# A change to a kernel

A Trainium2 kernel in raw Bass. Each change is traced through the code before it is run; then its result is given, and at the end why.

## The inputs

From the reference program:

~~~python
kernel_name = 'mk_gnn_preln_d2_gnn_r8_460af6'
~~~

The reference program's inputs, by name, type and shape:

~~~text
x: float32 [1250, 512]
src: int32 [21250]
dst: int32 [21250]
node_vec1: float32 [1250, 1]
L0_gnn_f_w1: float32 [64, 16]
L0_gnn_f_b1: float32 [16]
L0_gnn_f_w2: float32 [16, 16]
L0_gnn_f_b2: float32 [16]
L0_gnn_s1_w: float32 [4, 16, 512]
L0_gnn_s1_b: float32 [4, 512]
L0_gnn_b1_w: float32 [4, 16, 512]
L0_gnn_b1_b: float32 [4, 512]
L0_gnn_wq: float32 [4, 512, 512]
L0_gnn_bq: float32 [4, 512]
L0_gnn_wk: float32 [4, 512, 512]
L0_gnn_bk: float32 [4, 512]
L0_gnn_wv: float32 [4, 512, 512]
L0_gnn_bv: float32 [4, 512]
L0_gnn_wo: float32 [4, 512, 512]
L0_gnn_bo: float32 [4, 512]
L0_gnn_s2_w: float32 [4, 16, 512]
L0_gnn_s2_b: float32 [4, 512]
L0_gnn_b2_w: float32 [4, 16, 512]
L0_gnn_b2_b: float32 [4, 512]
L0_gnn_m_w1: float32 [4, 512, 512]
L0_gnn_m_b1: float32 [4, 512]
L0_gnn_m_w2: float32 [4, 512, 512]
L0_gnn_m_b2: float32 [4, 512]
L1_gnn_W1: float32 [512, 512]
L1_gnn_b1: float32 [512]
L1_gnn_W2: float32 [512, 512]
L1_gnn_b2: float32 [512]
~~~

## The kernel

This version passes the check below. Parts that the changes do not touch are left out, as marked.

~~~python
from contextlib import ExitStack
import concourse.bass as bass
from concourse import mybir
ALU = mybir.AluOpType
ACT = mybir.ActivationFunctionType
F32 = mybir.dt.float32
F32R = mybir.dt.float32r
F16 = mybir.dt.float16
BF16 = mybir.dt.bfloat16
I32 = mybir.dt.int32
AX_X = mybir.AxisListType.X
N = 1250
D = 512
E = 21250
L = 4
H = 4
# ... lines 17 to 19 left out
T = 125
NT = N // T
W = 2 * T
NC = NT // 2
KD = D // 128
# ... lines 25 to 28 left out
UNITS = 2 * H
EPS = 1e-5
SCALE = DH ** -0.5
BIG = 1e38
FLOOR = 1e30
MAGIC = 1.5 * 2.0 ** 23
# ... lines 35 to 41 stand in the diff
    counts_dram = nc.dram_tensor("counts_scratch", [N, N], F32, kind="Internal").ap()
    q_dram = nc.dram_tensor("q_scratch", [NC, 128, KD * W], F32, kind="Internal").ap()
    bias_dram = nc.dram_tensor("edge_bias_scratch", [N, N], F32, kind="Internal").ap()
    with ExitStack() as ctx:
        at = [(nc.sbuf_base + 31) // 32 * 32]
        def place(name, shape, dt, where):
            return nc.alloc_sbuf_tensor_at(name, shape, dt, offset=where)
        def region(nbytes):
            start = at[0]
            at[0] += (nbytes + 31) // 32 * 32
            assert at[0] <= nc.sbuf_usable_end, at[0]
            return start
        def sb(name, shape, dt=F32):
            n = 1
            for k in shape[1:]:
                n *= k
            return place(name, shape, dt, region(n * (2 if dt in (F16, BF16) else 4)))
        def sem(name):
            return ctx.enter_context(nc.semaphore(name))
        z = sb("z", [T, NT, D])
        r_kv = region(2 * 4 * KD * N + 2 * 4 * NT * D)
        kT = place("kT", [128, 2, KD, N], F32R, r_kv)
        V = place("V", [T, 2, NT, D], F32R, r_kv + 2 * 4 * KD * N)
        pbuf = sb("pbuf", [T, 2 * N])
# ... lines 66 to 89 stand in the diff
        ident = sb("ident", [128, 128])
        cols = sb("cols", [128, 3 * L * KD + KD])
        eps = sb("eps", [T, 1])
        stats = sb("stats", [T, 2, 6])
        mv = sb("mv", [T, 2, 2])
        lnv = sb("lnv", [T, 2])
        r0 = sb("r0", [T, 2])
        nt_a = sb("nt_a", [T, 2])
        nt_b = sb("nt_b", [T, 2])
        nt_c = sb("nt_c", [T, 2])
        rstd = sb("rstd", [T, 2])
        ztmp = sb("ztmp", [T, 2, D])
        nmx = sb("nmx", [T, 2])
        den = sb("den", [T, 2])
        dmx = sb("dmx", [T, 2])
        rden = sb("rden", [T, 2])
# ... lines 106 to 110 left out
        def packer(start, end):
            cur = [start]
            def pack(name, shape, dt=F32):
# ... lines 114 to 119 left out
                return place(name, shape, dt, here)
            return pack
        kv_end = r_kv + 2 * 4 * (KD * N + NT * D)
        late = packer(r_kv, kv_end)
        counts = late("counts", [T, NT, N])
# ... lines 125 to 131 stand in the diff
        early = packer(r_kv, kv_end)
        early2 = packer(r_bt, r_bt + 2 * 4 * N)
        embT = early2("embT", [2 * NFREQ, N])
        h1T = early("h1T", [C, N])
        oh_src = early("oh_src", [T, QUAD, N], BF16)
        oh_dst = early("oh_dst", [T, QUAD, T + 1], BF16)
        iota16 = early("iota16", [T, N], F16)
        iota_i = early("iota_i", [T, N], I32)
        zeros16 = early("zeros16", [T, D], BF16)
# ... lines 141 to 143 left out
        nb = early("nb", [2 * NFREQ, N])
        ph = early("ph", [2 * NFREQ, N])
# ... lines 146 to 151 left out
        ct = pbuf[:, 0:N]
# ... lines 153 to 168 left out
        ps = ctx.enter_context(nc.psum_tensor("ps", [128, 8, 512], F32))
        psf = ps[:, :, :].rearrange("p b n -> p (b n)")
        ps_S = psf[0:T, 0:N]
        ps_sb = ps[0:T, 0:4, :].rearrange("p (u a) n -> p u a n", u=2)
        ps_T = ps[:, 3:6, :]
        ps_yT = ps[:, 4:6, :]
        ps_q = ps[:, 6:8, :]
        s = {}
        for name in ("x_ld edge_ld small_ld brow_ld ident consts edge_f edge_t edgeT brow_t cols emb_u emb_r emb_f emb emb_h "
                     "h1 cond_mm condT rm rel cand cand_t red red_t tab prefix tabi onehot oh_used ct_mm ct ct_deg ct_t ct_e "
# ... lines 179 to 185 stand in the diff
        block = ctx.enter_context(nc.Block())
        def rows(ap2):
            return ((0, LOW_ROWS), (LOW_ROWS, T))
        def settled(eng):
            eng.sem_inc(s["settled"], 1)
        @block.sync
        def _(sp):
# ... lines 193 to 196 left out
            sp.dma_start(nb[:, :], node_vec1.rearrange("n a -> a n").to_broadcast([2 * NFREQ, N])).then_inc(s["small_ld"], 16)
# ... lines 198 to 201 left out
            for i, b in enumerate((bq, bk, m_b1)):
                sp.dma_start(brow[i * L * KD:(i + 1) * L * KD, :], b.rearrange("l (k p) -> (l k) p", p=128)).then_inc(s["brow_ld"], 16)
            sp.dma_start(brow[3 * L * KD:3 * L * KD + KD, :], g_b1.rearrange("(k p) -> k p", p=128)).then_inc(s["brow_ld"], 16)
            for t in range(NT):
                sp.dma_start(z[:, t, :], x[t * T:(t + 1) * T, :]).then_inc(s["x_ld"], 16)
            def load_w(slot, w, name):
                sp.dma_start(slot, w.rearrange("(k p) n -> p k n", p=128)).then_inc(s[name], 16)
            def lay(w, l):
# ... lines 210 to 219 stand in the diff
                    sp.dma_start(lnw[q:q + C, 0, :], lay(sw, l)).then_inc(s["ldLN"], 16)
                    sp.dma_start(lnw[q + C:q + C + 1, 0, :], row(sbias, l)).then_inc(s["ldLN"], 16)
                    sp.dma_start(lnw[q:q + C, 1, :], lay(bw, l)).then_inc(s["ldLN"], 16)
                    sp.dma_start(lnw[q + C:q + C + 1, 1, :], row(bbias, l)).then_inc(s["ldLN"], 16)
            def load_o(l):
# ... lines 225 to 232 stand in the diff
                    start = g * W + u * T + a
                    view = bias_dram[bass.ds(start, b - a), :] if not isinstance(g, int) else bias_dram[start:start + b - a, :]
                    sp.dma_start(bt[a:b, u, :], view).then_inc(s[f"st{u}"], 16)
# ... lines 236 to 244 stand in the diff
            with sp.Fori(0, NT) as t:
                sp.wait_ge(s["bdone"], t + 1)
# ... lines 247 to 258 stand in the diff
                sp.wait_ge(s["lnS"], 2 * l + 1)
                settled(sp)
                load_ln(l, s2_w, s2_b, b2_w, b2_b)
                with sp.Fori(0, NC - 1) as g:
                    G = l * NC + g
                    sp.wait_ge(s["qg"], AHEAD + H * (G + 1))
                    sp.dma_start(qc_flat, q_view(g + 1)).then_inc(s["q_ld"], 16)
                    for u in range(2):
                        sp.wait_ge(s["ttr"], AHEAD + (UNITS * G + UNITS - 1 + u))
                        load_bias(g + 1, u)
                sp.wait_ge(s["lnS"], 2 * l + 2)
# ... lines 270 to 289 stand in the diff
                    load_o(l + 1)
# ... lines 291 to 296 stand in the diff
            for c in range(NC):
                if c:
                    sp.wait_ge(s["g_xz"], c)
# ... lines 300 to 306 left out
        def _(pool):
            g = nc.gpsimd
            for name in AHEAD_OF:
# ... lines 310 to 314 left out
            g.iota(iota_i[:, :], pattern=[[1, N]], base=0, channel_multiplier=0).then_inc(s["consts"], 1)
# ... lines 316 to 336 left out
            g.memset(lnw[:, :, :], 0.0).then_inc(s["consts"], 1)
            pool.wait_ge(s["consts"], 12)
            g.memset(condS[:, :].bitcast(F32), 0.0).then_inc(s["consts"], 1)
# ... lines 340 to 345 stand in the diff
                g.tensor_scalar(blk_max[:, :, :], cblk[:, :, :], 1.0, None, ALU.max).then_inc(s["bmax"], 1)
                pool.wait_ge(s["bst_out"], AHEAD + t * 16)
                settled(pool)
# ... lines 349 to 352 left out
            def split_ln(i):
                pool.wait_ge(s["ldLN"], 192 * (i + 1))
                pool.wait_ge(s["sb"], AHEAD + NC * i)
                settled(pool)
                g.tensor_copy(lnS[:, :, :], lnw[:, :, :]).then_inc(s["lnhi"], 1)
                pool.wait_ge(s["lnhi"], i + 1)
                settled(pool)
                q = slice(32, 32 + C + 1)
                g.tensor_tensor(lnS[q, :, :], lnw[q, :, :], lnS[q, :, :].bitcast(F32), ALU.subtract).then_inc(s["lnS"], 1)
                pool.wait_ge(s["lnS"], i + 1)
                settled(pool)
            def cond_chunk(f, c):
                pool.wait_ge(s["sb"], AHEAD + f)
                settled(pool)
                g.tensor_copy(condc[:, :], condS[:, bass.ds(c * W, W)].bitcast(F32)).then_inc(s["condc"], 1)
            def q_head(G, h):
                pool.wait_ge(s["q_ld"], 16 * (G + 1))
                settled(pool)
                g.tensor_copy(qg[:, 0, h, :], qc[:, h, :]).then_inc(s["qgh"], 1)
                pool.wait_ge(s["qgh"], H * G + h + 1)
                settled(pool)
                g.tensor_tensor(qg[:, 1, h, :], qc[:, h, :], qg[:, 0, h, :].bitcast(F32), ALU.subtract).then_inc(s["qg"], 1)
# ... lines 375 to 381 stand in the diff
                    g.tensor_copy(vh, ztmp[:, u, :]).then_inc(s["vhi"], 1)
                    pool.wait_ge(s["vhi"], i + 1)
                    g.tensor_tensor(vl, ztmp[:, u, :], vh.bitcast(F32), ALU.subtract).then_inc(s["v_e"], 1)
            pool.wait_ge(s["condS"], 1)
            with pool.Fori(0, L) as l:
                split_ln(2 * l)
                cond_chunk(2 * NC * l, 0)
                with pool.Fori(0, NC - 1) as c:
# ... lines 390 to 395 stand in the diff
                    G = l * NC + g_
                    for h in range(H):
# ... lines 398 to 405 stand in the diff
        def _(act):
            sc = nc.scalar
            act.wait_ge(s["consts"], 14)
            act.wait_ge(s["emb_f"], 1)
            sc.activation(embT[:, :], phr[:, :], ACT.Sin, scale=6.2831850).then_inc(s["emb"], 1)
            act.wait_ge(s["emb_h"], 3)
            act.wait_ge(s["small_ld"], 16 * 5)
            sc.activation(h1T[:, :], psf[0:C, 0:N], ACT.Silu, bias=fb[:, 0:1]).then_inc(s["h1"], 1)
            sc.preload_act_table_set("natural_log_exp_and_others")
            for i, (a, b) in enumerate(COLS):
                act.wait_ge(s["cond_mm"], 3)
                sc.activation(condT[0:C, a:b], psf[0:C, 2048 + a:2048 + b], ACT.Identity, bias=fb[:, 1:2]).then_inc(s["condT"], 1)
            with act.Fori(0, NT) as t:
                act.wait_ge(s["ct_mm"], t + 1)
                act.wait_ge(s["ct_t"], AHEAD + 3 * t)
                act.wait_ge(s["ct_deg"], AHEAD + t)
                sc.activation(ct, ps_S, ACT.Copy).then_inc(s["ct"], 1)
                act.wait_ge(s["cnt_out"], AHEAD + 16 * t)
                for p, (a, b) in enumerate(PIECES):
                    act.wait_ge(s["ct_t"], AHEAD + (t * 3 + p + 1))
                    sc.activation(cblk[:, a:b, :], ps_T[0:T, p, 0:(b - a) * T].rearrange("p (t n) -> p t n", n=T),
                                  ACT.Copy).then_inc(s["ct_e"], 1)
                act.wait_ge(s["bmax"], t + 1)
                sc.activation(blk_ln[:, :, :], blk_max[:, :, :], ACT.Ln).then_inc(s["bln"], 1)
            def rsqrt0(f):
                act.wait_ge(s["stats"], f + 1)
                sc.activation(lnv[:, :], mv[:, :, 1], ACT.Ln, bias=eps[:, :]).then_inc(s["lnv"], 1)
                act.wait_ge(s["lnv"], f + 1)
# ... lines 434 to 457 stand in the diff
                    sc.activation(P[:, u, :], P[:, u, :], ACT.Exp, bias=nmx[:, u:u + 1], scale=-1.0,
                                  accum_out=den[:, u:u + 1]).then_inc(s["exp"], 1)
            def turn_out(U, h, u):
                for i, (a, b) in enumerate(PIECES):
                    act.wait_ge(s["Tp"], AHEAD + 3 * U + i + 1)
                    sc.activation(PT[:, h % 2, 0, a:b, u * T:(u + 1) * T],
                                  ps_T[0:T, i, 0:(b - a) * T].rearrange("p (t n) -> p t n", n=T), ACT.Copy).then_inc(s["Thi"], 1)
            def attn_out(G, h):
                act.wait_ge(s["PV"], H * G + h + 1)
                sc.activation(outTg[:, h, :], ps_q[:, h % 2, 0:W], ACT.Copy).then_inc(s["oT"], 1)
            def attn_group(G, last):
                for k in range(UNITS):
                    h, u = k // 2, k % 2
                    turn_out(UNITS * G + k, h, u)
# ... lines 472 to 478 left out
            F0 = NC
            with act.Fori(0, L) as l:
                f = 2 * NC * l
                rsqrt0(F0 + f)
                with act.Fori(0, NC - 1) as c:
                    yT_out(f + c)
                    rsqrt0(F0 + f + c + 1)
# ... lines 486 to 490 left out
                exp_unit(UNITS * NC * l, 0)
                exp_unit(UNITS * NC * l + 1, 1)
                with act.Fori(0, NC - 1) as g_:
                    attn_group(l * NC + g_, False)
# ... lines 495 to 500 stand in the diff
                    h_out(l, c)
                yT_out(f2 + NC - 1)
                h_out(l, NC - 1)
            fg = 2 * NC * L
            act.wait_ge(s["g_dg"], 1)
            sc.activation(dis_a[:, :], dis_b[:, :], ACT.Ln).then_inc(s["g_dg"], 1)
            act.wait_ge(s["g_dg"], 2)
            sc.activation(dis0[:, :], dis_a[:, :], ACT.Exp, scale=-0.5).then_inc(s["g_dg"], 1)
            for c in range(NC):
                rsqrt0(F0 + fg + c)
                yT_out(fg + c)
            for j in range(KD):
                act.wait_ge(s["g_agd"], j + 1)
                sc.activation(aggT[:, j, :], aggT[:, j, :], ACT.Relu,
                              bias=cols[:, 3 * L * KD + j:3 * L * KD + j + 1]).then_inc(s["g_agT"], 1)
        @block.vector
        def _(dve):
# ... lines 518 to 532 left out
            v.tensor_tensor(phr[:, :], ph[:, :], phr[:, :], ALU.subtract).then_inc(s["emb_f"], 1)
# ... lines 534 to 559 left out
            v.tensor_copy(cols[:, L * KD:], ps[:, 6, L * KD:3 * L * KD + KD]).then_inc(s["cols"], 1)
# ... lines 561 to 587 left out
            v.tensor_tensor(condS[64:64 + C + 1, :], condT[:, :], condS[0:C + 1, :].bitcast(F32), ALU.subtract).then_inc(s["condS"], 1)
            with dve.Fori(0, NT) as t:
# ... lines 590 to 601 left out
                dve.wait_ge(s["ct"], AHEAD + (t + 1))
                v.tensor_reduce(deg[:, bass.ds(t, 1)], ct, AX_X, ALU.add).then_inc(s["ct_deg"], 1)
# ... lines 604 to 615 left out
            def front_norm(f, c):
                dve.wait_ge(s["r0"], f + 1)
                dve.wait_ge(s["stats"], f + 1)
                v.scalar_tensor_tensor(out=nt_a[:, :], in0=mv[:, :, 1], scalar=EPS, in1=r0[:, :], op0=ALU.add,
                                       op1=ALU.mult).then_inc(s["nw"], 1)
                dve.wait_ge(s["nw"], 4 * f + 1)
                v.tensor_tensor(nt_b[:, :], nt_a[:, :], r0[:, :], ALU.mult).then_inc(s["nw"], 1)
                dve.wait_ge(s["nw"], 4 * f + 2)
                v.tensor_scalar(nt_c[:, :], nt_b[:, :], -0.5, 1.5, ALU.mult, ALU.add).then_inc(s["nw"], 1)
                dve.wait_ge(s["nw"], 4 * f + 3)
                v.tensor_tensor(rstd[:, :], nt_c[:, :], r0[:, :], ALU.mult).then_inc(s["nw"], 1)
                dve.wait_ge(s["nw"], 4 * f + 4)
                for u in range(2):
                    e = v.tensor_scalar(xn[:, u, :], tile_of(c, u), mv[:, u, 0:1], rstd[:, u:u + 1], ALU.subtract, ALU.mult)
                e.then_inc(s["xn"], 1)
            def front_mod(f):
                dve.wait_ge(s["sb"], AHEAD + f + 1)
                dve.wait_ge(s["xn"], F0 + f + 1)
                dve.wait_ge(s["yTp"], AHEAD + f)
# ... lines 635 to 642 left out
            F0 = NC
            dve.wait_ge(s["x_ld"], 16 * NT)
            dve.wait_ge(s["ct_t"], AHEAD + 3 * NT)
            for c in range(NC):
                front_stats(c, c)
# ... lines 648 to 656 stand in the diff
                                           op1=ALU.subtract).then_inc(s["k_e"], 1)
            def v_out(l, c):
                dve.wait_ge(s["ldA"], 64 * (l + 1))
                dve.wait_ge(s["v_mm"], l * NC + c + 1)
                dve.wait_ge(s["v_e"], AHEAD + 2 * (l * NC + c))
                for u in range(2):
                    v.tensor_tensor(ztmp[:, u, :], ps_q[0:T, u, :], bvb[:, :], ALU.add).then_inc(s["vt"], 1)
            def score_max(G, U, u, first):
                dve.wait_ge(s["S"], U + 1)
                dve.wait_ge(s[f"st{u}"], 32 * (G + 1))
                if not first:
                    dve.wait_ge(s["Tp"], AHEAD + (3 * (U - 1)))
                settled(dve)
                v.tensor_tensor_reduce(out=P[:, u, :], in0=ps_S, in1=bt[:, u, :], scale=-1.0, scalar=FLOOR,
                                       op0=ALU.add, op1=ALU.min, accum_out=nmx[:, u:u + 1]).then_inc(s["ttr"], 1)
            def normalise(U, u):
                dve.wait_ge(s["exp"], U + 1)
                v.tensor_scalar(dmx[:, u:u + 1], den[:, u:u + 1], 1e-30, None, ALU.max).then_inc(s["dmx"], 1)
                dve.wait_ge(s["dmx"], U + 1)
                v.reciprocal(rden[:, u:u + 1], dmx[:, u:u + 1]).then_inc(s["rden"], 1)
                dve.wait_ge(s["rden"], U + 1)
                v.tensor_scalar(P[:, u, :], P[:, u, :], rden[:, u:u + 1], None, ALU.mult).then_inc(s["P"], 1)
            def turn_low(U, h, u):
                for i, (a, b) in enumerate(PIECES):
                    dve.wait_ge(s["Thi"], 3 * U + i + 1)
                    o = PT[:, h % 2, :, a:b, u * T:(u + 1) * T]
                    v.tensor_tensor(o[:, 1], ps_T[0:T, i, 0:(b - a) * T].rearrange("p (t n) -> p t n", n=T),
                                    o[:, 0].bitcast(F32), ALU.subtract).then_inc(s["Te"], 1)
            def attn_add(l, g_):
                dve.wait_ge(s["ldO"], 32 * (l + 1))
                G = l * NC + g_
                for u in range(2):
                    dve.wait_ge(s["wo_mm"], 2 * G + u + 1)
                    v.tensor_tensor(ztmp[:, u, :], ps_q[0:T, u, :], bob[:, :], ALU.add).then_inc(s["zt"], 1)
                for u in range(2):
                    dve.wait_ge(s["zt"], 2 * G + u + 1)
                    v.tensor_tensor(tile_of(g_, u), tile_of(g_, u), ztmp[:, u, :], ALU.add).then_inc(s["zB"], 1)
            def mlp_add(l, c):
                dve.wait_ge(s["ldM"], 48 * (l + 1))
                a = l * NC + c
                for u in range(2):
                    dve.wait_ge(s["o_mm"], 2 * a + u + 1)
                    v.tensor_tensor(ztmp[:, u, :], ps_q[0:T, u, :], b2b[:, :], ALU.add).then_inc(s["zct"], 1)
                for u in range(2):
                    dve.wait_ge(s["zct"], 2 * a + u + 1)
                    v.tensor_tensor(tile_of(c, u), tile_of(c, u), ztmp[:, u, :], ALU.add).then_inc(s["zC"], 1)
            def attn_chunk(l, g_, last):
                G = l * NC + g_
                for k in range(UNITS):
                    n = k + 2
                    if n < UNITS or not last:
                        score_max(G + n // UNITS, UNITS * G + n, n % 2, False)
                    turn_low(UNITS * G + k, k // 2, k % 2)
                    if n < UNITS or not last:
                        normalise(UNITS * G + n, n % 2)
                attn_add(l, g_)
            dve.wait_ge(s["z0"], NC)
            with dve.Fori(0, L) as l:
                f = 2 * NC * l
                dve.wait_ge(s["zC"], AHEAD + f)
                front_stats(F0 + f, 0)
# ... lines 718 to 728 stand in the diff
                    score_max(l * NC, UNITS * NC * l + u, u, True)
                    normalise(UNITS * NC * l + u, u)
                with dve.Fori(0, NC - 1) as g_:
                    attn_chunk(l, g_, False)
                attn_chunk(l, NC - 1, True)
                dve.wait_ge(s["zB"], AHEAD + f + 2 * NC)
                dve.wait_ge(s["Tp"], AHEAD + 3 * UNITS * NC * (l + 1))
                f2 = 2 * NC * l + NC
# ... lines 737 to 747 stand in the diff
            v.tensor_tensor(dis_a[:, :], dis_b[:, :], dis0[:, :], ALU.mult).then_inc(s["g_dg"], 1)
            dve.wait_ge(s["g_dg"], 4)
            v.tensor_tensor(dis_a[:, :], dis_a[:, :], dis0[:, :], ALU.mult).then_inc(s["g_dg"], 1)
            dve.wait_ge(s["g_dg"], 5)
            v.tensor_scalar(dis_b[:, :], dis_a[:, :], -0.5, 1.5, ALU.mult, ALU.add).then_inc(s["g_dg"], 1)
            dve.wait_ge(s["g_dg"], 6)
            v.tensor_tensor(dis[:, :], dis_b[:, :], dis0[:, :], ALU.mult).then_inc(s["g_dg"], 1)
            dve.wait_ge(s["g_dg"], 7)
            for t in range(NT):
                e = v.tensor_scalar(diags[:, t * T:(t + 1) * T], ident[0:T, 0:T], dis[:, t:t + 1], None, ALU.mult)
            e.then_inc(s["g_diag"], 1)
            dve.wait_ge(s["g_cnt"], 16 * NT)
            for t in range(NT):
                e = v.tensor_tensor(counts[:, t, t * T:(t + 1) * T], counts[:, t, t * T:(t + 1) * T], ident[0:T, 0:T], ALU.add)
            e.then_inc(s["g_A"], 1)
            fg = 2 * NC * L
            dve.wait_ge(s["zC"], AHEAD + fg)
            for c in range(NC):
                dve.wait_ge(s["g_x"], 32 * (c + 1))
                v.tensor_tensor(z[:, 2 * c:2 * c + 2, :], z[:, 2 * c:2 * c + 2, :], xs[:, :, :], ALU.add).then_inc(s["g_xz"], 1)
                dve.wait_ge(s["g_xz"], c + 1)
                front_stats(F0 + fg + c, c)
                front_norm(F0 + fg + c, c)
# ... lines 771 to 776 stand in the diff
                                    ALU.mult).then_inc(s["g_hs"], 1)
            dve.wait_ge(s["g_bc"], 1)
            v.tensor_copy(disb[:, :], psf[:, 0:N]).then_inc(s["g_disb"], 1)
            dve.wait_ge(s["g_disb"], 1)
            for j in range(KD):
                dve.wait_ge(s["g_ag"], j + 1)
                o = 1536 * (j % 2)
                v.tensor_tensor(aggT[:, j, :], psf[:, o:o + N], disb[:, :], ALU.mult).then_inc(s["g_agd"], 1)
            for t in range(NT):
                dve.wait_ge(s["g_hs_mm"], NT + t + 1)
                v.tensor_scalar(hs[:, t, :], ps_q[0:T, t % 2, :], dis[:, t:t + 1], None, ALU.mult).then_inc(s["g_hs"], 1)
# ... lines 788 to 794 left out
        def _(pe):
            mm = nc.tensor.matmul
# ... lines 797 to 814 left out
            for a, b in COLS:
                mm(psf[0:C, a:b], fw1[:, :], embT[:, a:b], start=True, stop=True).then_inc(s["emb_h"], 1)
            pe.wait_ge(s["h1"], 1)
            pe.wait_ge(s["cols"], 1)
            pe.wait_ge(s["tabi"], 1)
            pe.wait_ge(s["edgeT"], 1)
            for a, b in COLS:
                mm(psf[0:C, 2048 + a:2048 + b], fw2[:, :], h1T[:, a:b], start=True, stop=True).then_inc(s["cond_mm"], 1)
            pe.wait_ge(s["consts"], 14)
            pe.wait_ge(s["condT"], 3)
            mm(ps[0:T, 7, :], zeros16[:, 0:T], zeros16[:, :], start=True, stop=True).then_inc(s["oh_used"], QUAD)
            with pe.Fori(0, NT) as t:
                quads = pe.value_load(tab[0:1, bass.ds(t + NT, 1)], min_val=1, max_val=EC // QUAD + 1)
                before = pe.value_load(tab[0:1, bass.ds(t + 2 * NT, 1)], min_val=0, max_val=(EC // QUAD + 1) * NT)
                pe.wait_ge(s["ct"], AHEAD + t)
# ... lines 830 to 842 left out
                pe.wait_ge(s["ct"], AHEAD + t + 1)
                pe.wait_ge(s["ct_e"], AHEAD + 3 * t)
                for p, (a, b) in enumerate(PIECES):
                    for m in range(a, b):
                        e = turn(ps_T[0:T, p, (m - a) * T:(m - a + 1) * T], ct[:, m * T:(m + 1) * T], ident[0:T, 0:T])
                    e.then_inc(s["ct_t"], 1)
            def product(out_, lhs, rhs, start, stop):
                for i, (a, b) in enumerate(((0, 0), (0, 1), (1, 0))):
                    e = mm(out_, lhs(a), rhs(b), start=start and i == 0, stop=stop and i == 2)
                return e
            def scale_bias(f, i):
# ... lines 854 to 856 left out
                for u in range(2):
                    for a in range(2):
                        e = mm(ps_sb[:, u, a, :], condc[:, u * T:(u + 1) * T], lnS[:, a, :], start=True, stop=True)
                e.then_inc(s["sb"], 1)
            def turn_y(f, k_e=None):
                pe.wait_ge(s["y"], AHEAD + f + 1)
                pe.wait_ge(s["yT"], AHEAD + f)
                if k_e is not None:
                    pe.wait_ge(s["k_e"], AHEAD + k_e)
                for k in range(KD):
                    for u in range(2):
# ... lines 868 to 909 stand in the diff
                pe.wait_ge(s["qg"], AHEAD + (H * G + h + 1))
                pe.wait_ge(s["ttr"], AHEAD + U)
                for a, b in COLS:
                    e = product(psf[0:T, a:b], lambda i: qg[:, i, h, u * T:(u + 1) * T], lambda i: kT[:, i, h, a:b], True, True)
                e.then_inc(s["S"], 1)
            def turn_probs(U, u):
                pe.wait_ge(s["P"], U + 1)
                pe.wait_ge(s["Te"], AHEAD + 3 * U)
                for p, (a, b) in enumerate(PIECES):
                    for m in range(a, b):
                        e = turn(ps_T[0:T, p, (m - a) * T:(m - a + 1) * T], P[:, u, m * T:(m + 1) * T], ident[0:T, 0:T])
                    e.then_inc(s["Tp"], 1)
            def attend(G, h, part):
                ms = (range(0, NT // 2), range(NT // 2, NT), range(NT))[part]
                if part != 1:
                    pe.wait_ge(s["Te"], AHEAD + 3 * UNITS * G + 3 * (2 * h + 2))
                    if h < 2:
                        pe.wait_ge(s["zB"], AHEAD + 2 * G)
                    else:
                        pe.wait_ge(s["oT"], H * G + h - 1)
                for m in ms:
                    e = product(ps_q[:, h % 2, 0:W], lambda i: V[:, i, m, h * DH:(h + 1) * DH], lambda i: PT[:, h % 2, i, m, :],
                                m == 0, m == NT - 1)
                if part != 0:
                    e.then_inc(s["PV"], 1)
            def attn_group(l, g_, last):
                G = l * NC + g_
                for k in range(UNITS):
                    n = k + 2
                    if n < UNITS or not last:
                        scores(G + n // UNITS, UNITS * G + n, n % UNITS // 2, n % 2)
                    turn_probs(UNITS * G + k, k % 2)
                    if k >= 2:
                        attend(G, k // 2 - 1, k % 2)
                attend(G, H - 1, 2)
# ... lines 945 to 951 stand in the diff
                pe.wait_ge(s["zC"], AHEAD + 2 * NC * l)
                settled(pe)
                turn_y(2 * NC * l)
                with pe.Fori(0, NC - 1) as c:
                    project(l, c, True)
                project(l, NC - 1, False)
                pe.wait_ge(s["k_e"], AHEAD + KD * NC * (l + 1))
                pe.wait_ge(s["v_e"], AHEAD + 2 * NC * (l + 1))
                for u in range(2):
                    scores(l * NC, UNITS * NC * l + u, 0, u)
                with pe.Fori(0, NC - 1) as g_:
                    attn_group(l, g_, False)
                attn_group(l, NC - 1, True)
                pe.wait_ge(s["ttr"], AHEAD + UNITS * NC * (l + 1))
                pe.wait_ge(s["Te"], AHEAD + 3 * UNITS * NC * (l + 1))
                scale_bias(2 * NC * l + NC, 2 * l + 1)
                turn_y(2 * NC * l + NC)
                pe.wait_ge(s["zB"], AHEAD + 2 * NC * (l + 1))
                settled(pe)
                with pe.Fori(0, NC - 1) as c:
# ... lines 972 to 985 stand in the diff
                e = mm(psf[:, a:b], ones[:, :], diags[:, a:b], start=True, stop=True)
            e.then_inc(s["g_bc"], 1)
# ... lines 988 to 990 left out
            for j in range(KD):
# ... lines 992 to 994 left out
                for a, b in COLS:
                    for m in range(NT):
                        e = mm(psf[:, o + a:o + b], hs[:, m, j * 128:(j + 1) * 128], counts[:, m, a:b],
# ... lines 998 to 1008 stand in the diff
                if t >= 2:
                    pe.wait_ge(s["g_fin"], t - 1)
                for m in range(NT):
                    e = mm(ps[0:T, t % 2, :], counts[:, m, t * T:(t + 1) * T], hs[:, m, :], start=(m == 0), stop=(m == NT - 1))
                e.then_inc(s["g_ft"], 1)
_P = "L0_gnn_"
_INS = ["x", "src", "dst", "node_vec1"] + [_P + n for n in (
    "f_w1 f_b1 f_w2 f_b2 s1_w s1_b b1_w b1_b wq bq wk bk wv bv wo bo s2_w s2_b b2_w b2_b m_w1 m_b1 m_w2 m_b2").split()] + [
# ... lines 1017 to 1032 left out
~~~

## The check

Each version is built for the chip and then run in the instruction-level simulator with its race detector on. The run must end, and the outputs must be finite and agree with the reference within bounds. A version can fail by a data race, a semaphore race, a deadlock, NaN or inf, wrong values, a read of memory that it has not written, or a refusal by the build. The simulator fills memory that was never written with NaN and refuses most reads of bytes that still belong to an earlier tile. The race detector takes semaphore waits and drains, with what follows from them, as order. Queue order serves between TensorE's matmuls and transposes, except in the row-tile case below; on another engine it does not order a compute instruction's write after an earlier compute instruction's read, whatever the distance. It also counts as data races, when nothing orders them, two engines on one PSUM bank and 32-partition quadrant, reads included; two matmuls from different row tiles of one tiling mode into one bank and quadrant; and two Pool instructions in which different Q7 cores both read or both write the same 16 partitions, the cores being counted from each operand's start partition. A wait on an engine's compute instruction covers its earlier compute instructions. Most reads of SBUF or PSUM bytes last written under another tensor's name are refused, padding included.

## Change 1, to the kernel above

~~~diff
--- before.py
+++ after.py
@@ -35,7 +35,7 @@
 COLS = [(0, 512), (512, 1024), (1024, N)]
 PIECES = [(0, 4), (4, 8), (8, NT)]
 AHEAD = 1
-AHEAD_OF = "sb y yT yTp zC v_e ct ct_t ct_deg ct_e bst_out ttr Te zB k_e Tp cnt_out q_st qg".split()
+AHEAD_OF = "sb y yT yTp zC v_e ct ct_t ct_deg ct_e bst_out ttr Te zB k_e Tp cnt_out q_st qg wa vt".split()
 LOW_ROWS = 112
 def build(nc, x, src, dst, node_vec1, f_w1, f_b1, f_w2, f_b2, s1_w, s1_b, b1_w, b1_b, wq, bq, wk, bk, wv, bv,
           wo, bo, s2_w, s2_b, b2_w, b2_b, m_w1, m_b1, m_w2, m_b2, g_W1, g_b1, g_W2, g_b2, out):
@@ -66,24 +66,27 @@
         P = pbuf[:, :].rearrange("p (b n) -> p b n", b=2)
         xn = pbuf[:, 0:2 * D].rearrange("p (u d) -> p u d", u=2)
         y = pbuf[:, 2 * D:4 * D].rearrange("p (u d) -> p u d", u=2)
-        r_pt = region(2 * 2 * 4 * NT * W)
+        r_pt = region(2 * 2 * 4 * NT * W + 2 * 4 * N)
         PT = place("PT", [T, 2, 2, NT, W], F32R, r_pt)
-        wa = place("wa", [128, 3, KD, D], F32, r_pt)
-        WQ, WK, WV = (wa[:, i] for i in range(3))
-        r_bt = region(2 * 4 * N)
+        wa = place("wa", [128, 3, 2, KD, D], F32R, r_pt)
+        WV, WK, WQ = (wa[:, i] for i in range(3))
+        r_bt = r_pt + 2 * 2 * 4 * NT * W
         bt = place("bt", [T, 2, N], F32, r_bt)
-        wm = sb("wm", [128, 3, KD, D])
-        WO, M1, M2 = (wm[:, i] for i in range(3))
+        r_wm = region(4 * 3 * KD * D)
+        wm = place("wm", [128, 3, KD, D], F32, r_wm)
+        WO = wm[:, 0]
+        wa_raw = place("wa_raw", [128, 3, KD, D], F32, r_kv)
+        wmS = place("wmS", [128, 2, 2, KD, D], F32R, r_kv + 4 * 3 * KD * D)
+        hT = place("hT", [128, 2, KD, W], F32R, r_kv + 4 * 7 * KD * D)
         lnw = sb("lnw", [KC, 2, D])
         lnS = sb("lnS", [KC, 2, D], F32R)
         bvb = sb("bvb", [T, D])
         bob = sb("bob", [T, D])
         b2b = sb("b2b", [T, D])
         outTg = sb("outTg", [128, KD, W])
-        yTc = outTg
         r_qg = region(2 * 4 * KD * W)
         qg = place("qg", [128, 2, KD, W], F32R, r_qg)
-        hTc = place("hTc", [128, KD, W], F32, r_qg)
+        yT = place("yT", [128, 2, KD, W], F32R, r_qg)
         qc = sb("qc", [128, KD, W])
         condS = sb("condS", [KC, N], F32R)
         condc = sb("condc", [KC, W], F32R)
@@ -125,7 +128,8 @@
         disb = late("disb", [128, N])
         aggT = late("aggT", [128, KD, N])
         ones = late("ones", [T, 128])
-        hs = place("hs", [T, NT, D], F32, r_pt + 2 * 4 * KD * D)
+        hs = place("hs", [T, NT, D], F32, r_wm)
+        W2 = place("W2", [128, KD, D], F32, r_pt)
         late2 = packer(r_bt, r_bt + 2 * 4 * N)
         diags = late2("diags", [T, N])
         xs = late2("xs", [T, 2, D])
@@ -179,7 +183,7 @@
                      "bmax bln bmask bdone bst_out cnt_out condS0 condS lnhi lnS onesr "
                      "bn stats lnv r0 nw xn sb ysc y yTp yT condc condc_used "
                      "ldA ldLN ldO ldM q_mm q_e k_mm k_e v_mm v_e "
-                     "S ttr exp dmx rden P Tp Te PV oT wo_mm zt zB st0 st1 qg qgh q_st q_ld khi vt vhi Thi "
+                     "S ttr exp dmx rden P Tp Te PV oT wo_mm zt zB st0 st1 qg qgh q_st q_ld khi vt vhi Thi wa_hi wa wm_hi wmS yThi hhi hraw ldG "
                      "h_mm h_e o_mm zct zC "
                      "g_cnt g_x g_xz g_A g_dg g_diag g_bc g_disb g_hs_mm g_hs g_ag g_agd g_agT g_ft g_fin g_fz g_out z0 settled").split():
             s[name] = sem(name)
@@ -210,10 +214,10 @@
                 return w[bass.ds(l, 1)].rearrange("a k n -> (a k) n") if not isinstance(l, int) else w[l]
             def row(b, l):
                 return b[bass.ds(l, 1), :] if not isinstance(l, int) else b[l:l + 1, :]
-            def load_attn(l):
-                load_w(WQ, lay(wq, l), "ldA")
-                load_w(WK, lay(wk, l), "ldA")
-                load_w(WV, lay(wv, l), "ldA")
+            def load_attn(l, to):
+                load_w(to[:, 0], lay(wv, l), "ldA")
+                load_w(to[:, 1], lay(wk, l), "ldA")
+                load_w(to[:, 2], lay(wq, l), "ldA")
                 sp.dma_start(bvb[:, :], row(bv, l).to_broadcast([T, D])).then_inc(s["ldA"], 16)
             def load_ln(l, sw, sbias, bw, bbias):
                 for q in (0, 32, 64):
@@ -225,8 +229,8 @@
                 load_w(WO, lay(wo, l), "ldO")
                 sp.dma_start(bob[:, :], row(bo, l).to_broadcast([T, D])).then_inc(s["ldO"], 16)
             def load_m(l):
-                load_w(M1, lay(m_w1, l), "ldM")
-                load_w(M2, lay(m_w2, l), "ldM")
+                load_w(wm[:, 1], lay(m_w1, l), "ldM")
+                load_w(wm[:, 2], lay(m_w2, l), "ldM")
                 sp.dma_start(b2b[:, :], row(m_b2, l).to_broadcast([T, D])).then_inc(s["ldM"], 16)
             def load_bias(g, u):
                 for a, b in ((0, LOW_ROWS), (LOW_ROWS, T)):
@@ -236,9 +240,10 @@
             def q_view(c):
                 return q_dram[c] if isinstance(c, int) else q_dram[bass.ds(c, 1)].rearrange("a p n -> (a p) n")
             qc_flat = qc[:, :, :].rearrange("p k n -> p (k n)")
-            load_attn(0)
+            load_attn(0, wm)
             sp.wait_ge(s["consts"], 14)
             load_ln(0, s1_w, s1_b, b1_w, b1_b)
+            sp.wait_ge(s["wa"], AHEAD + 3)
             load_o(0)
             load_m(0)
             by_tile = [d.rearrange("(a p) m -> p a m", p=T) for d in (counts_dram, bias_dram)]
@@ -247,12 +252,14 @@
                 for d, blk, name in zip(by_tile, (cblk, blk_bias), ("cnt_out", "bst_out")):
                     sp.dma_start(d[:, :, bass.ds(t * T, T)], blk[:, :, :]).then_inc(s[name], 16)
             sp.wait_ge(s["bst_out"], AHEAD + 16 * NT)
-            load_bias(0, 0)
-            load_bias(0, 1)
             def layer(l, last):
                 with sp.Fori(0, NC) as c:
                     sp.wait_ge(s["q_e"], KD * (l * NC + c + 1))
                     sp.dma_start(q_view(c), qc_flat).then_inc(s["q_st"], 16)
+                sp.wait_ge(s["q_mm"], KD * NC * (l + 1))
+                settled(sp)
+                for u in range(2):
+                    load_bias(0, u)
                 sp.wait_ge(s["q_st"], AHEAD + 16 * NC * (l + 1))
                 settled(sp)
                 sp.dma_start(qc_flat, q_view(0)).then_inc(s["q_ld"], 16)
@@ -270,20 +277,14 @@
                 settled(sp)
                 if not last:
                     load_ln(l + 1, s1_w, s1_b, b1_w, b1_b)
-                    for u in range(2):
-                        sp.wait_ge(s["ttr"], AHEAD + (UNITS * NC * (l + 1) - 1 + u))
-                        load_bias(0, u)
                 sp.wait_ge(s["PV"], H * NC * (l + 1))
                 settled(sp)
                 if not last:
-                    load_attn(l + 1)
+                    load_attn(l + 1, wa_raw)
                 else:
-                    load_w(WQ, g_W1, "ldA")
-                    load_w(WK, g_W2, "ldA")
+                    for i in range(3):
+                        load_w(wa_raw[:, i], g_W1, "ldA")
                     sp.dma_start(bvb[:, :], g_b2.rearrange("(a n) -> a n", a=1).to_broadcast([T, D])).then_inc(s["ldA"], 16)
-                    sp.wait_ge(s["cnt_out"], AHEAD + 16 * NT)
-                    for t in range(NT):
-                        sp.dma_start(counts[:, t, :], counts_dram[t * T:(t + 1) * T, :]).then_inc(s["g_cnt"], 16)
                 sp.wait_ge(s["zB"], AHEAD + (2 * NC * (l + 1)))
                 settled(sp)
                 if not last:
@@ -291,6 +292,12 @@
                 sp.wait_ge(s["zC"], AHEAD + (2 * NC * (l + 1)))
                 if not last:
                     load_m(l + 1)
+                else:
+                    sp.wait_ge(s["wa"], AHEAD + 3 * (L + 1))
+                    load_w(W2[:, :, :], g_W2, "ldG")
+                    sp.wait_ge(s["cnt_out"], AHEAD + 16 * NT)
+                    for t in range(NT):
+                        sp.dma_start(counts[:, t, :], counts_dram[t * T:(t + 1) * T, :]).then_inc(s["g_cnt"], 16)
             with sp.Fori(0, L - 1) as l:
                 layer(l, False)
             layer(L - 1, True)
@@ -340,6 +347,16 @@
             pool.wait_ge(s["consts"], 13)
             g.memset(lnS[:, :, :].bitcast(F32), 0.0).then_inc(s["consts"], 1)
             pool.wait_ge(s["consts"], 14)
+            def split_wa(raw, l, i):
+                n = 3 * l + i
+                pool.wait_ge(s["ldA"], 64 * (l + 1))
+                settled(pool)
+                g.tensor_copy(wa[:, i, 0], raw[:, i]).then_inc(s["wa_hi"], 1)
+                pool.wait_ge(s["wa_hi"], n + 1)
+                settled(pool)
+                g.tensor_tensor(wa[:, i, 1], raw[:, i], wa[:, i, 0].bitcast(F32), ALU.subtract).then_inc(s["wa"], 1)
+            for i in range(3):
+                split_wa(wm, 0, i)
             with pool.Fori(0, NT) as t:
                 pool.wait_ge(s["ct_e"], AHEAD + 3 * (t + 1))
                 settled(pool)
@@ -375,7 +392,7 @@
             def v_split(l, c):
                 for u in range(2):
                     i = 2 * (l * NC + c) + u
-                    pool.wait_ge(s["vt"], i + 1)
+                    pool.wait_ge(s["vt"], AHEAD + i + 1)
                     settled(pool)
                     vh = V[:, 0, bass.ds(2 * c + u, 1), :].rearrange("p a d -> p (a d)")
                     vl = V[:, 1, bass.ds(2 * c + u, 1), :].rearrange("p a d -> p (a d)")
@@ -390,6 +407,8 @@
                     cond_chunk(2 * NC * l + c + 1, c + 1)
                     v_split(l, c)
                 v_split(l, NC - 1)
+                pool.wait_ge(s["v_mm"], NC * (l + 1))
+                settled(pool)
                 for h in range(H):
                     q_head(l * NC, h)
                 with pool.Fori(0, NC - 1) as g_:
@@ -398,8 +417,10 @@
                         pool.wait_ge(s["S"], UNITS * G + 2 * h + 2)
                         q_head(G + 1, h)
                 split_ln(2 * l + 1)
-                with pool.Fori(0, NC) as c:
+                for c in range(NC):
                     cond_chunk(2 * NC * l + NC + c, c)
+                    if c >= 2:
+                        split_wa(wa_raw, l + 1, c - 2)
             pool.wait_ge(s["zC"], AHEAD + 2 * NC * L)
             g.memset(ones[:, :], 1.0).then_inc(s["onesr"], 1)
         @block.scalar
@@ -434,24 +455,30 @@
                 sc.activation(r0[:, :], lnv[:, :], ACT.Exp, scale=-0.5).then_inc(s["r0"], 1)
             def yT_out(f):
                 act.wait_ge(s["yTp"], AHEAD + f + 1)
-                sc.activation(yTc[:, :, :].rearrange("p (a k) n -> p a (k n)", a=2), ps_yT[:, :, 0:2 * W], ACT.Copy).then_inc(s["yT"], 1)
+                sc.activation(yT[:, 0].rearrange("p (a k) n -> p a (k n)", a=2), ps_yT[:, :, 0:2 * W], ACT.Copy).then_inc(s["yThi"], 1)
             def q_out(l, c):
-                act.wait_ge(s["q_mm"], l * NC + c + 1)
                 act.wait_ge(s["q_st"], AHEAD + 16 * (l * NC + c))
                 act.wait_ge(s["qg"], AHEAD + H * NC * l)
                 for j in range(KD):
+                    act.wait_ge(s["q_mm"], KD * (l * NC + c) + j + 1)
                     sc.activation(qc[:, j, :], ps_q[:, j // 2, (j % 2) * W:(j % 2 + 1) * W], ACT.Identity,
                                   bias=cols[:, bass.ds(l * KD + j, 1)], scale=SCALE).then_inc(s["q_e"], 1)
             def k_out(l, c):
-                act.wait_ge(s["k_mm"], l * NC + c + 1)
                 for j in range(KD):
+                    act.wait_ge(s["k_mm"], KD * (l * NC + c) + j + 1)
                     sc.activation(kT[:, 0, j, bass.ds(c * W, W)], ps_yT[:, j // 2, (j % 2) * W:(j % 2 + 1) * W], ACT.Identity,
                                   bias=cols[:, bass.ds(l * KD + (L * KD + j), 1)]).then_inc(s["khi"], 1)
             def h_out(l, c):
-                act.wait_ge(s["h_mm"], l * NC + c + 1)
                 for j in range(KD):
-                    sc.activation(hTc[:, j, :], ps_q[:, j // 2, (j % 2) * W:(j % 2 + 1) * W], ACT.Relu,
-                                  bias=cols[:, bass.ds(2 * L * KD + l * KD + j, 1)]).then_inc(s["h_e"], 1)
+                    act.wait_ge(s["h_mm"], KD * (l * NC + c) + j + 1)
+                    for o, name in ((hT[:, 0, j, :], "hhi"), (qc[:, j, :], "hraw")):
+                        sc.activation(o, ps_q[:, j // 2, (j % 2) * W:(j % 2 + 1) * W], ACT.Relu,
+                                      bias=cols[:, bass.ds(2 * L * KD + l * KD + j, 1)]).then_inc(s[name], 1)
+            def split_m(l):
+                act.wait_ge(s["ldM"], 48 * (l + 1))
+                act.wait_ge(s["PV"], H * NC * (l + 1))
+                for i in range(2):
+                    sc.activation(wmS[:, i, 0], wm[:, 1 + i], ACT.Copy).then_inc(s["wm_hi"], 1)
             def exp_unit(U, u):
                 act.wait_ge(s["ttr"], AHEAD + U + 1)
                 if u is not None:
@@ -495,6 +522,7 @@
                 attn_group(l * NC + NC - 1, True)
                 f2 = 2 * NC * l + NC
                 rsqrt0(F0 + f2)
+                split_m(l)
                 with act.Fori(0, NC - 1) as c:
                     yT_out(f2 + c)
                     rsqrt0(F0 + f2 + c + 1)
@@ -648,9 +676,20 @@
                 front_norm(c, c)
                 dve.wait_ge(s["xn"], c + 1)
                 v.tensor_scalar(z[:, 2 * c:2 * c + 2, :], xn, 0.0, None, ALU.max).then_inc(s["z0"], 1)
+            def yT_low(f):
+                dve.wait_ge(s["yThi"], f + 1)
+                v.tensor_tensor(yT[:, 1].rearrange("p (a k) n -> p a (k n)", a=2), ps_yT[:, :, 0:2 * W],
+                                yT[:, 0].bitcast(F32).rearrange("p (a k) n -> p a (k n)", a=2), ALU.subtract).then_inc(s["yT"], 1)
+            def h_low(l, c):
+                for j in range(KD):
+                    dve.wait_ge(s["hraw"], KD * (l * NC + c) + j + 1)
+                    v.tensor_tensor(hT[:, 1, j, :], qc[:, j, :], hT[:, 0, j, :].bitcast(F32), ALU.subtract).then_inc(s["h_e"], 1)
+            def split_m(l, i):
+                dve.wait_ge(s["wm_hi"], 2 * l + i + 1)
+                v.tensor_tensor(wmS[:, i, 1], wm[:, 1 + i], wmS[:, i, 0].bitcast(F32), ALU.subtract).then_inc(s["wmS"], 1)
             def k_out(l, c):
-                dve.wait_ge(s["khi"], KD * (l * NC + c + 1))
                 for j in range(KD):
+                    dve.wait_ge(s["khi"], KD * (l * NC + c) + j + 1)
                     v.scalar_tensor_tensor(out=kT[:, 1, j, bass.ds(c * W, W)], in0=ps_yT[:, j // 2, (j % 2) * W:(j % 2 + 1) * W],
                                            scalar=cols[:, bass.ds(l * KD + (L * KD + j), 1)],
                                            in1=kT[:, 0, j, bass.ds(c * W, W)].bitcast(F32), op0=ALU.add,
@@ -718,11 +757,13 @@
                 front_norm(F0 + f, 0)
                 front_mod(f)
                 with dve.Fori(0, NC - 1) as c:
+                    yT_low(f + c)
                     front_stats(F0 + f + c + 1, c + 1)
+                    front_norm(F0 + f + c + 1, c + 1)
                     k_out(l, c)
-                    front_norm(F0 + f + c + 1, c + 1)
                     front_mod(f + c + 1)
                     v_out(l, c)
+                yT_low(f + NC - 1)
                 k_out(l, NC - 1)
                 v_out(l, NC - 1)
                 for u in range(2):
@@ -737,11 +778,17 @@
                 front_stats(F0 + f2, 0)
                 front_norm(F0 + f2, 0)
                 front_mod(f2)
+                split_m(l, 0)
+                split_m(l, 1)
                 with dve.Fori(0, NC - 1) as c:
+                    yT_low(f2 + c)
                     front_stats(F0 + f2 + c + 1, c + 1)
                     front_norm(F0 + f2 + c + 1, c + 1)
+                    h_low(l, c)
                     front_mod(f2 + c + 1)
                     mlp_add(l, c)
+                yT_low(f2 + NC - 1)
+                h_low(l, NC - 1)
                 mlp_add(l, NC - 1)
             v.tensor_scalar(dis_b[:, :], deg[:, :], 1.0, None, ALU.add).then_inc(s["g_dg"], 1)
             dve.wait_ge(s["g_dg"], 3)
@@ -771,6 +818,7 @@
                 dve.wait_ge(s["xn"], F0 + fg + c + 1)
                 dve.wait_ge(s["yTp"], AHEAD + fg + c)
                 v.tensor_scalar(y, xn, 0.0, None, ALU.max).then_inc(s["y"], 1)
+                yT_low(fg + c)
                 for u in range(2):
                     dve.wait_ge(s["g_hs_mm"], 2 * c + u + 1)
                     v.tensor_scalar(hs[:, 2 * c + u, :], ps_q[0:T, u, :], dis[:, 2 * c + u:2 * c + u + 1], None,
@@ -868,42 +916,44 @@
                         o = (k % 2) * W + u * T
                         e = turn(ps_yT[:, k // 2, o:o + T], y[:, u, k * 128:(k + 1) * 128], ident[0:T, 0:T])
                 e.then_inc(s["yTp"], 1)
-            def features(out_banks, w, rhs):
+            def features(out_banks, w, rhs, name):
                 for j in range(KD):
                     for k in range(KD):
-                        e = mm(out_banks[:, j // 2, (j % 2) * W:(j % 2 + 1) * W], w[:, k, j * 128:(j + 1) * 128], rhs[:, k, :],
-                               start=(k == 0), stop=(k == KD - 1))
-                return e
+                        e = product(out_banks[:, j // 2, (j % 2) * W:(j % 2 + 1) * W], lambda i: w[:, i, k, j * 128:(j + 1) * 128],
+                                    lambda i: rhs[:, i, k, :], k == 0, k == KD - 1)
+                    e.then_inc(s[name], 1)
             def nodes(u, lhs, w):
                 for k in range(KD):
-                    e = mm(ps_q[0:T, u, :], lhs[:, k, u * T:(u + 1) * T], w[:, k, :], start=(k == 0), stop=(k == KD - 1))
+                    e = product(ps_q[0:T, u, :], lambda i: lhs[:, i, k, u * T:(u + 1) * T], lambda i: w[:, i, k, :],
+                                k == 0, k == KD - 1)
                 return e
             def project(l, c, more):
                 a, f = l * NC + c, 2 * NC * l + c
                 pe.wait_ge(s["yT"], AHEAD + f + 1)
-                pe.wait_ge(s["ldA"], 64 * (l + 1))
-                pe.wait_ge(s["v_e"], AHEAD + 2 * a)
-                features(ps_q, WQ, yTc).then_inc(s["q_mm"], 1)
-                features(ps_yT, WK, yTc).then_inc(s["k_mm"], 1)
+                pe.wait_ge(s["wa"], AHEAD + 3 * (l + 1))
+                pe.wait_ge(s["vt"], AHEAD + 2 * a)
+                features(ps_q, WQ, yT, "q_mm")
+                features(ps_yT, WK, yT, "k_mm")
                 if more:
                     scale_bias(f + 1, 2 * l)
                 pe.wait_ge(s["q_e"], KD * (a + 1))
                 for u in range(2):
-                    e = nodes(u, yTc, WV)
+                    e = nodes(u, yT, WV)
                 e.then_inc(s["v_mm"], 1)
                 if more:
                     turn_y(f + 1, KD * (a + 1))
             def mlp(l, c, more):
                 a, f = l * NC + c, 2 * NC * l + NC + c
                 pe.wait_ge(s["yT"], AHEAD + f + 1)
-                pe.wait_ge(s["ldM"], 48 * (l + 1))
+                pe.wait_ge(s["wmS"], 2 * l + 1)
                 pe.wait_ge(s["zC"], AHEAD + 2 * a)
-                features(ps_q, M1, yTc).then_inc(s["h_mm"], 1)
+                features(ps_q, wmS[:, 0], yT, "h_mm")
                 if more:
                     scale_bias(f + 1, 2 * l + 1)
                 pe.wait_ge(s["h_e"], KD * (a + 1))
-                for u in range(2):
-                    nodes(u, hTc, M2).then_inc(s["o_mm"], 1)
+                pe.wait_ge(s["wmS"], 2 * l + 2)
+                for u in range(2):
+                    nodes(u, hT, wmS[:, 1]).then_inc(s["o_mm"], 1)
                 if more:
                     turn_y(f + 1)
             def scores(G, U, h, u):
@@ -945,7 +995,9 @@
                 pe.wait_ge(s["oT"], H * (G + 1))
                 pe.wait_ge(s["ldO"], 32 * (l + 1))
                 for u in range(2):
-                    nodes(u, outTg, WO).then_inc(s["wo_mm"], 1)
+                    for k in range(KD):
+                        e = mm(ps_q[0:T, u, :], outTg[:, k, u * T:(u + 1) * T], WO[:, k, :], start=(k == 0), stop=(k == KD - 1))
+                    e.then_inc(s["wo_mm"], 1)
             pe.wait_ge(s["ct_e"], AHEAD + 3 * NT)
             with pe.Fori(0, L) as l:
                 scale_bias(2 * NC * l, 2 * l)
@@ -972,14 +1024,14 @@
                     mlp(l, c, True)
                 mlp(l, NC - 1, False)
             fg = 2 * NC * L
-            pe.wait_ge(s["ldA"], 64 * L + 48)
+            pe.wait_ge(s["wa"], AHEAD + 3 * (L + 1))
             pe.wait_ge(s["zC"], AHEAD + 2 * NC * L)
             for c in range(NC):
                 turn_y(fg + c)
                 pe.wait_ge(s["yT"], AHEAD + fg + c + 1)
                 pe.wait_ge(s["g_hs"], 2 * c)
                 for u in range(2):
-                    nodes(u, yTc, WQ).then_inc(s["g_hs_mm"], 1)
+                    nodes(u, yT, WQ).then_inc(s["g_hs_mm"], 1)
             pe.wait_ge(s["g_diag"], 1)
             pe.wait_ge(s["onesr"], 1)
             for a, b in COLS:
@@ -998,11 +1050,12 @@
                                start=(m == 0), stop=(m == NT - 1))
                 e.then_inc(s["g_ag"], 1)
             pe.wait_ge(s["g_agT"], KD)
+            pe.wait_ge(s["ldG"], 16)
             for t in range(NT):
                 if t >= 2:
                     pe.wait_ge(s["g_hs"], NT + t - 1)
                 for k in range(KD):
-                    e = mm(ps_q[0:T, t % 2, :], aggT[:, k, t * T:(t + 1) * T], WK[:, k, :], start=(k == 0), stop=(k == KD - 1))
+                    e = mm(ps_q[0:T, t % 2, :], aggT[:, k, t * T:(t + 1) * T], W2[:, k, :], start=(k == 0), stop=(k == KD - 1))
                 e.then_inc(s["g_hs_mm"], 1)
             pe.wait_ge(s["g_hs"], 2 * NT)
             for t in range(NT):
~~~

### Trace

1. Diff in order, without judgement.
 - AHEAD_OF gains wa and vt, so both start at 1.
 - The r_pt region grows by 2*4*N. wa becomes a hi/lo F32R tensor. bt moves to r_pt + 2*2*4*NT*W. wa_raw, wmS and hT go over r_kv, yT over r_qg, hs over wm, and W2 over r_pt.
 - New semaphores are wa_hi, wa, wm_hi, wmS, yThi, hhi, hraw and ldG.
 - SP: load_attn takes a target. load_o(0) waits on wa. The bias loads wait on q_mm. The tail loads g_W1 three times, then W2 and counts.
 - Pool: split_wa runs before the count loop and inside the MLP loop. v_split uses AHEAD. A wait on v_mm is added.
 - ACT: yT_out writes the hi half. q_out, k_out and h_out wait per j. split_m is new.
 - DVE: yT_low, h_low and split_m are new, and k_out waits per j.
 - PE: features increments per j and uses product. nodes, project, mlp and the tail change operands and waits.

2. Space. PT takes 2*2*4*10*250 = 40000 bytes and bt 10000, so the region is 50000. wa takes 3*2*4*4*512 = 49152, which fits. wm stays 24576, so the SBUF total does not grow. r_kv is 8*(5000+5120) = 80960. wa_raw ends at 24576, wmS at 57344 and hT at 65344, all inside. hs needs 20480 of wm's 24576.

3. Start-up overlap. bt begins at byte 40000 of r_pt. wa[:,2,0] covers 32768..40960 and wa[:,2,1] covers 40960..49152. `early2 = packer(r_bt, ...)` puts embT at 40000..45000. Who orders embT against split_wa(wm, 0, 2)? ACT does `act.wait_ge(s["consts"], 14)` before the Sin that writes embT, and PE reads embT in the emb_h matmuls. Pool waits for consts 13, does its last memset, waits for 14, and goes to split_wa. Its waits there are ldA >= 64, then wa_hi >= 1, 2, 3. None of them follows emb or emb_h.

4. Could an earlier Pool wait cover it? The Sin itself waits for the 14th consts increment, which comes from the last Pool memset. No Pool wait placed before that point can therefore cover the Sin. ldA comes from SP loads issued before SP's own consts wait. SP lines 193 to 201 are partly left out, so a wait there cannot be fully excluded, but none is printed. On the printed lines, Pool's write of wa[:,2] is unordered with ACT's write and PE's read of embT.

5. First projection, l = 0, c = 0. PE waits for yT >= 2, wa >= 4 and vt >= 1, then calls features(ps_q, WQ, yT, "q_mm"). The output of j is `out_banks[:, j // 2, (j % 2) * W:...]`: j=0 is bank 6 columns 0..250, j=1 is bank 6 columns 250..500, and j=2,3 are bank 7. After j=0's 12 matmuls q_mm becomes 1, and PE goes on to j=1 in bank 6 with no wait.

6. ACT q_out(0, 0): q_st >= 1 and qg >= 1 are met by AHEAD. `act.wait_ge(s["q_mm"], KD * (l * NC + c) + j + 1)` asks for 1 at j=0, then ACT reads `ps_q[:, 0, 0:W]`, which is bank 6 on all 128 partitions. Does anything hold PE's j=1 matmuls until that read ends? PE's next wait on q_e is `pe.wait_ge(s["q_e"], KD * (a + 1))`, placed after all of q and k. So PE writes bank 6 columns 250..500 while ACT reads columns 0..250. The Trainium skill's PSUM page says that such a pair on one bank and quadrant collides even at disjoint columns. The old code incremented once, after all 16 matmuls, and ACT waited for that. This order is lost.

7. The same pattern elsewhere. features(ps_yT, WK, ...) writes bank 4 for j=0 and 1. ACT k_out reads j=0 after the first k_mm increment while PE writes j=1. DVE k_out now waits only for khi >= j+1, so DVE reads bank 4 for j=0 while ACT may read bank 4 for j=1. The removed wait was `khi >= KD * (l * NC + c + 1)`. h_out has the pattern too: h_mm per j in banks 6 and 7.

8. Is the accumulation itself right? In features j=1's start matmul clears the written bits of bank 6 after j=0's group is complete, so no sum is lost. In nodes each group closes before the next one opens in its bank. product carries start only at k=0, i=0. Those values hold.

9. yT. ACT writes yT[:,0] after yTp, DVE waits for yThi and reads ps_yT with one PSUM input and one SBUF input, and PE waits for yT before writing banks 4 and 5. These are legal operands and are ordered. Overwriting yT for chunk c+1 follows yTp, which PE issues after chunk c's nodes.

10. MLP. wmS and hT lie over kT and V. split_m on ACT waits for PV >= H*NC*(l+1), after all scores and attends. h_low reads qc and hT[:,0]. PE waits for h_e >= KD*(a+1) before nodes, and the next h_out follows a later h_mm, so reuse is ordered.

11. Counts. The tail's three g_W1 loads and its bvb load give 3*16+16 = 64, so ldA reaches 64*(L+1), which split_wa(wa_raw, L, i) needs. At start-up load_o(0) waits for wa >= 4, met by three splits. vt >= 1 + 2a waits for the previous chunk's ps_q reads. W2 over r_pt overlaps WV, which is dead in the tail. No deadlock appears: the start-up splits need only ldA, which SP issues before its wait.

12. Weighing. The PSUM bank conflict in q_out rests entirely on printed lines, holds in every layer, and no schedule orders PE's j=1 matmuls with ACT's j=0 read. The embT overlap is met earlier and is also an unordered pair. If Pool's write came before PE's read, it would still be unordered with ACT's write, so the race report is likelier. Both faults lead to the same forecast: the race detector should report a data race.

Verdict before the run: it fails with a data race (chance of passing: 4 in 100).

### Result

The version failed with a data race.

~~~text
RaceCondition: Single-core race (core 0)
WRITE(wa_54) without proper synchronization with prior op READ(embT_100) which is PE instruction #9, but this WRITE is only synchronized with PE instructions through #0.
Prior Instruction I-3411 :  PE Matmult wait:S[small_ld]>=80 out=[dt.float32@ps_set:[[4096, 16], [1, 512]]] in=[dt.float32@embT_100_set:[[1250, 64], [1, 512]], dt.float32@fw1_118_set:[[16, 64], [1, 16]]] start_tensor_calc=True stop_tensor_calc=True tile_size=(64, 32) tile_position=(0, 0)  update:S[emb_h]++1
Current Instruction I-606 :  PL TensorCopy out=[dt.float32r@wa_54_set+8192:[[12288, 128], [1, 2048]]] in=[dt.float32@wm_56_set+4096:[[6144, 128], [1, 2048]]]  update:S[wa_hi]++1
~~~

## Trying a fix

Step 3 found it: `wa_54`+8192 is `wa[:, 2, 0]`, read from `wm_56`+4096, over `embT_100`, which the `emb_h` matmul reads. The start-up splits must follow every user of the `r_bt` start-up space; after the count loop they do. Step 6 and the tail's `diags` over `WQ` need order too.

~~~diff
--- before.py
+++ after.py
@@ -244,7 +244,4 @@
             sp.wait_ge(s["consts"], 14)
             load_ln(0, s1_w, s1_b, b1_w, b1_b)
-            sp.wait_ge(s["wa"], AHEAD + 3)
-            load_o(0)
-            load_m(0)
             by_tile = [d.rearrange("(a p) m -> p a m", p=T) for d in (counts_dram, bias_dram)]
             with sp.Fori(0, NT) as t:
@@ -253,4 +250,7 @@
                     sp.dma_start(d[:, :, bass.ds(t * T, T)], blk[:, :, :]).then_inc(s[name], 16)
             sp.wait_ge(s["bst_out"], AHEAD + 16 * NT)
+            sp.wait_ge(s["wa"], AHEAD + 3)
+            load_o(0)
+            load_m(0)
             def layer(l, last):
                 with sp.Fori(0, NC) as c:
@@ -356,6 +356,4 @@
                 settled(pool)
                 g.tensor_tensor(wa[:, i, 1], raw[:, i], wa[:, i, 0].bitcast(F32), ALU.subtract).then_inc(s["wa"], 1)
-            for i in range(3):
-                split_wa(wm, 0, i)
             with pool.Fori(0, NT) as t:
                 pool.wait_ge(s["ct_e"], AHEAD + 3 * (t + 1))
@@ -400,4 +398,8 @@
                     pool.wait_ge(s["vhi"], i + 1)
                     g.tensor_tensor(vl, ztmp[:, u, :], vh.bitcast(F32), ALU.subtract).then_inc(s["v_e"], 1)
+            pool.wait_ge(s["bst_out"], AHEAD + 16 * NT)
+            settled(pool)
+            for i in range(3):
+                split_wa(wm, 0, i)
             pool.wait_ge(s["condS"], 1)
             with pool.Fori(0, L) as l:
@@ -461,15 +463,15 @@
                 act.wait_ge(s["qg"], AHEAD + H * NC * l)
                 for j in range(KD):
-                    act.wait_ge(s["q_mm"], KD * (l * NC + c) + j + 1)
+                    act.wait_ge(s["q_mm"], KD * (l * NC + c) + j // 2 * 2 + 2)
                     sc.activation(qc[:, j, :], ps_q[:, j // 2, (j % 2) * W:(j % 2 + 1) * W], ACT.Identity,
                                   bias=cols[:, bass.ds(l * KD + j, 1)], scale=SCALE).then_inc(s["q_e"], 1)
             def k_out(l, c):
                 for j in range(KD):
-                    act.wait_ge(s["k_mm"], KD * (l * NC + c) + j + 1)
+                    act.wait_ge(s["k_mm"], KD * (l * NC + c) + j // 2 * 2 + 2)
                     sc.activation(kT[:, 0, j, bass.ds(c * W, W)], ps_yT[:, j // 2, (j % 2) * W:(j % 2 + 1) * W], ACT.Identity,
                                   bias=cols[:, bass.ds(l * KD + (L * KD + j), 1)]).then_inc(s["khi"], 1)
             def h_out(l, c):
                 for j in range(KD):
-                    act.wait_ge(s["h_mm"], KD * (l * NC + c) + j + 1)
+                    act.wait_ge(s["h_mm"], KD * (l * NC + c) + j // 2 * 2 + 2)
                     for o, name in ((hT[:, 0, j, :], "hhi"), (qc[:, j, :], "hraw")):
                         sc.activation(o, ps_q[:, j // 2, (j % 2) * W:(j % 2 + 1) * W], ACT.Relu,
@@ -690,5 +692,5 @@
             def k_out(l, c):
                 for j in range(KD):
-                    dve.wait_ge(s["khi"], KD * (l * NC + c) + j + 1)
+                    dve.wait_ge(s["khi"], KD * (l * NC + c) + j // 2 * 2 + 2)
                     v.scalar_tensor_tensor(out=kT[:, 1, j, bass.ds(c * W, W)], in0=ps_yT[:, j // 2, (j % 2) * W:(j % 2 + 1) * W],
                                            scalar=cols[:, bass.ds(l * KD + (L * KD + j), 1)],
@@ -801,4 +803,5 @@
             v.tensor_tensor(dis[:, :], dis_b[:, :], dis0[:, :], ALU.mult).then_inc(s["g_dg"], 1)
             dve.wait_ge(s["g_dg"], 7)
+            dve.wait_ge(s["wa"], AHEAD + 3 * (L + 1))
             for t in range(NT):
                 e = v.tensor_scalar(diags[:, t * T:(t + 1) * T], ident[0:T, 0:T], dis[:, t:t + 1], None, ALU.mult)
@@ -1032,5 +1035,5 @@
                 pe.wait_ge(s["g_hs"], 2 * c)
                 for u in range(2):
-                    nodes(u, yT, WQ).then_inc(s["g_hs_mm"], 1)
+                    nodes(u, yT, WK).then_inc(s["g_hs_mm"], 1)
             pe.wait_ge(s["g_diag"], 1)
             pe.wait_ge(s["onesr"], 1)
~~~

The last `ct_e` and `bst_out` waits put the splits after the `embT` matmuls. SP's `wa` wait moves past the count loop, so it cannot block the loop's stores. Waits rounded to two features keep PE, ACT and DVE off one bank. The tail reads `WK`, clear of `W2`, `diags` and `xs`, and DVE writes `diags` only after the last split. A pass is likelier than not; left-out lines could hide a further overlap or count. Chance of passing: 74 in 100.

The patched version passed the check.

The pass confirms the patch as a whole; it was not run on a chip. No run tested the bank waits or the tail hunks alone. The race is cured, with more order than the printed lines need (left-out lines may place a count-loop buffer there): "must follow every user" reaches past the one printed reader in conflict, `embT`'s matmuls, for which `emb_h` would do, and the Pool's `bst_out` wait adds nothing for it. Given up is the overlap of the start-up splits, `load_o(0)` and `load_m(0)` with the count loop.

## Why change 1 failed

A write must be ordered after another engine's earlier read of the same bytes; the rule comes from the message and the check. Before the change `wa` was filled by DMA in the first 24576 bytes of `r_pt`, and `embT` lay in a separate region, so these lines needed no wait between them.

A chip could be harmed. The Trainium skill's overview says that engines run independently and that unsynced access to the same memory is a real hazard. An early Pool write would spoil `embT`, or the Sin would spoil the end of WQ's high half and the start of its low half. How often is not run.

The trace in hindsight. Steps 3 and 4 decided it: they name the buffers and the engines of the pair in the message, and they hold.

The result settles step 4's doubt about left-out SP lines: no hidden wait gave the order. Step 12's guess that a race report was likelier held.

The second fault, steps 6 and 7, is likely real, but no run showed it; the patched version lacks it, since `j // 2 * 2 + 2` waits for both halves of a bank, on ACT and on DVE.

The trace missed a tail fault, also shown by no run: `diags` at bytes 40000 to 45000 of `r_pt` and `xs` after it lie over `wa[:, 2]`, the end of its high half and its low half, while `nodes(u, yT, WQ)` still reads WQ. The patched version reads WK and makes DVE wait for `wa` before `diags`.

To carry over. When a buffer grows over a neighbouring region, list every name placed there, start-up and tail ones included, and find for each the wait that orders the new writer with its readers and writers. When one increment becomes one per slice, check that no other engine can still be reading or writing a slice in the same PSUM bank and 32-partition quadrant as the slice being read.
